# A change to a kernel

A Trainium2 kernel in Tile. Each change is traced through the code before it is run; then its result is given, and at the end why.

## The kernel

This version passes the check below. Parts that the changes do not touch are left out, as marked.

~~~python
from contextlib import ExitStack
import concourse.bass as bass
import concourse.tile as tile
from concourse import mybir
from concourse.masks import make_identity
from concourse._compat import with_exitstack
F32 = mybir.dt.float32
F16 = mybir.dt.float16
BF16 = mybir.dt.bfloat16
I32 = mybir.dt.int32
U16 = mybir.dt.uint16
AF = mybir.ActivationFunctionType
# ... lines 13 to 15 left out
def _bcast_rows(ap, n_part, width, offset=0):
    return bass.AP(tensor=ap.tensor, offset=ap.offset + offset, ap=[[0, n_part], [1, width]])
F32R = mybir.dt.float32r
N = 1250
T = 10
ROWS = [min(128, N - t * 128) for t in range(T)]
PE_ = 125
J = 3
GE = J * PE_
NG = 110
W = 16
NPAD = 1280
def general_arm(tc, out_ctx, x, src, dst, etype, ln_w, w_rel, w_root, conv_bias, wo, w_gat, a_gat, out,
                ident, ones, eps5, eps6, const, wt, xs_full, cnt_raw):
    nc = tc.nc
    ctx = out_ctx
    N, D = x.shape
    E = src.shape[0]
    F = w_root.shape[1]
    P = 125
    T = N // P
    NCH = E // P
    QP = 110
    J = NCH // QP
    U = 8
    KD = D // 128
# ... lines 42 to 44 left out
    FB = [(0, 128), (128, 256), (256, F)]
    xs = [t_[:P] for t_ in xs_full]
    cnt = cnt_raw.bitcast(U16)[:P, :T * 2 * N].rearrange("p (t r n) -> p t r n", t=T, r=2)
    lnw = const.tile([128, KD], F32, name="lnw_g")
    bias = const.tile([P, F], F32, name="bias_g")
    wpool_ctx = ExitStack()
    wo_p = wpool_ctx.enter_context(tc.tile_pool(name="wo_p", bufs=1, side="right"))
    wcat = [w[:, :3 * F] for w in wt]
    wo_sb = wo_p.tile([128, 3, D], F32, name="wo_g")
    with ExitStack() as ec:
        ep = ec.enter_context(tc.tile_pool(name="ep", bufs=1))
        eraw = ep.tile([QP, 3, J * P], I32, name="eraw")
        for i, (a, eng) in enumerate(((dst, nc.sync), (src, nc.scalar), (etype, nc.gpsimd))):
            eng.dma_start(eraw[:, i, :], a.rearrange("(q e) -> q e", q=QP))
        lnw_row = ep.tile([KD, 128], F32, name="lnw_row")
        nc.scalar.dma_start(lnw_row, ln_w.rearrange("(k p) -> k p", p=128))
        nc.scalar.dma_start(bias, _bcast_rows(conv_bias, P, F))
        for t in range(T):
            nc.sync.dma_start(xs[t], x[t * P:(t + 1) * P, :])
        for i, w in enumerate((w_root, w_rel[0], w_rel[1])):
            for k in range(KD):
                nc.scalar.dma_start(wcat[k][:, i * F:(i + 1) * F], w[k * 128:(k + 1) * 128, :])
        for i, (f0, f1) in enumerate(FB):
            nc.gpsimd.dma_start(wo_sb[:f1 - f0, i, :], wo[f0:f1, :])
# ... lines 69 to 71 left out
        nc.vector.scalar_tensor_tensor(
            ef[:, 0], eraw[:, 2, :].rearrange("q (j e) -> q j e", j=J), float(N), dstf,
            op0=ALU.mult, op1=ALU.add,
        )
        nc.vector.tensor_copy(ef[:, 1], eraw[:, 1, :].rearrange("q (j e) -> q j e", j=J))
        meta = ep.tile([P, NCH + U, 2], F32, name="meta")
        nc.vector.memset(meta[:, NCH:, :], -4.0 * N)
# ... lines 79 to 91 left out
        nc.vector.tensor_scalar(chunk_back, chunk_no, -1.0, float(NCH + 1), op0=ALU.mult, op1=ALU.add)
        lo = ep.tile([QP, J], F32, name="lo")
        nc.vector.tensor_reduce(lo, dstf, AX.X, ALU.min)
        nc.vector.tensor_scalar_add(lo, lo, -float(P))
        hi = ep.tile([QP, J], F32, name="hi")
        nc.vector.tensor_reduce(hi, dstf, AX.X, ALU.max)
        hit = ep.tile([QP, T, J], F32, name="hit")
        nc.vector.tensor_tensor(hit, first_node, lo[:, None, :].to_broadcast([QP, T, J]), ALU.is_gt)
        hit2 = ep.tile([QP, T, J], F32, name="hit2")
        nc.vector.tensor_tensor(hit2, first_node, hi[:, None, :].to_broadcast([QP, T, J]), ALU.is_le)
        nc.vector.tensor_mul(hit, hit, hit2)
        ends = ep.tile([QP, 2, T, J], F32, name="ends")
        for i, c in enumerate((chunk_back, chunk_no)):
            nc.vector.tensor_mul(ends[:, i], hit, c[:, None, :].to_broadcast([QP, T, J]))
        ends_q = ep.tile([QP, 2 * T], F32, name="ends_q")
        nc.vector.tensor_reduce(ends_q, ends.rearrange("q i t j -> q (i t) j"), AX.X, ALU.max)
        bounds = ep.tile([1, 2, T], I32, name="bounds")
        with tc.tile_pool(name="eps", bufs=2, space=PSUM) as eps:
            for i in range(2):
                for j in range(J):
                    pt = eps.tile([128, 128], F32, name="pt")
                    nc.tensor.transpose(pt[:P, :QP], ef[:, i, j, :], ident[:QP, :QP])
                    nc.vector.tensor_scalar_add(
                        meta[:, j:NCH:J, i], pt[:P, :QP], -float(N) if i == 0 else 0.0
# ... lines 116 to 124 left out
            nc.vector.tensor_scalar(ends_r[:, 0], ends_r[:, 0], -1.0, float(NCH), op0=ALU.mult, op1=ALU.add)
# ... lines 126 to 128 left out
            nc.tensor.transpose(pt[:, :KD], lnw_row, ident[:KD, :KD])
            nc.vector.tensor_copy(lnw, pt[:, :KD])
# ... lines 131 to 135 left out
        def add_zeros(acc, start):
            for r in range(2):
                for n, (c0, c1) in enumerate(SPLIT):
                    nc.tensor.matmul(acc[:, r, n, :c1 - c0], zeros[:, :128], zeros[:, :c1 - c0],
                                     start=start, stop=not start)
        for t in range(T):
# ... lines 142 to 145 left out
            with tc.For_i(begin, end, U) as c:
                cur = cur_p.tile([P, U, 2], F32, name="cur")
                nc.vector.tensor_copy(cur, meta[:, bass.ds(c, U), :])
                for u in range(U):
# ... lines 150 to 153 left out
                    for r in range(2):
                        for n, (c0, c1) in enumerate(SPLIT):
                            nc.tensor.matmul(acc[:, r, n, :c1 - c0], hot_d[:, r, :], hot_s[:, c0:c1],
                                             start=False, stop=False)
            add_zeros(acc, False)
            for n, (c0, c1) in enumerate(SPLIT):
                nc.vector.tensor_copy(cnt[:, t, 0, c0:c1], acc[:P, 0, n, :c1 - c0])
                nc.scalar.activation(cnt[:, t, 1, c0:c1], acc[:P, 1, n, :c1 - c0], AF.Copy)
    yh = ctx.enter_context(tc.tile_pool(name="yh", bufs=1))
    ps = ctx.enter_context(tc.tile_pool(name="ps", bufs=2, space=PSUM))
# ... lines 164 to 166 left out
    def norm_relu(work, xt):
# ... lines 168 to 173 left out
        nc.scalar.activation(rstd, mv[:, 1:2], AF.Sqrt, bias=eps5[:P], scale=1.0)
        nc.vector.reciprocal(rstd, rstd)
        nmr = small("nmr")
        nc.vector.scalar_tensor_tensor(nmr, mv[:, 0:1], -1.0, rstd, op0=ALU.mult, op1=ALU.mult)
        h = work.tile([P, D], F32, name="h")
        nc.scalar.activation(h, xt, AF.Relu, bias=nmr, scale=rstd)
        return h
    def transposed(work, h, scale):
        hT = work.tile([128, KD, P], F32, name="hT")
        for g in range(KD // 4):
# ... lines 184 to 188 left out
            if scale is None:
                nc.scalar.activation(o, pt[:, :, :P], AF.Copy)
            else:
                nc.vector.tensor_mul(
                    o, pt[:, :, :P], scale[:, 4 * g:4 * g + 4, None].to_broadcast([128, 4, P])
# ... lines 194 to 201 left out
    with tc.tile_pool(name="work1", bufs=1) as work:
        def norms(t, _):
            h = norm_relu(work, xs[t])
            sq = work.tile([P, D], F32, name="sq", bufs=1)
            ssq = small("ssq")
            nc.scalar.activation(sq, h, AF.Square, accum_out=ssq)
            rms = small("rms")
            nc.scalar.activation(rms, ssq, AF.Sqrt, bias=eps6[:P], scale=1.0 / D)
            nc.vector.reciprocal(rms, rms)
            nc.gpsimd.tensor_add(xs[t], xs[t], h)
# ... lines 212 to 215 left out
        def products(t, kept):
            hT, rms = kept
            py = ps.tile([P, 2, 512], F32, name="mm")
            for n in range(2):
                for k in range(KD):
                    nc.tensor.matmul(py[:, n, :HALF], hT[:, k, :], wcat[k][:, n * HALF:(n + 1) * HALF],
                                     start=(k == 0), stop=(k == KD - 1))
            y = yh.tile([P, WY], F32, name=f"y{t}", tag=f"yh{t}")
            ys[t] = y
            nc.vector.scalar_tensor_tensor(y[:, :F], py[:, 0, :F], rms, bias, op0=ALU.mult, op1=ALU.add)
            nc.vector.tensor_scalar(y[:, F:HALF], py[:, 0, F:HALF], rms, None, op0=ALU.mult)
            nc.scalar.activation(y[:, HALF:2 * F], py[:, 1, :2 * F - HALF], AF.Copy, scale=rms)
            nc.scalar.activation(y[:, 2 * F + 1:3 * F + 1], py[:, 1, 2 * F - HALF:HALF], AF.Copy, scale=rms)
# ... lines 229 to 231 left out
    wg = wt
    for k in range(KD):
        nc.sync.dma_start(wg[k], w_gat[k * 128:(k + 1) * 128, :])
    with tc.tile_pool(name="work2", bufs=1) as work:
        def by_src(t, _):
# ... lines 237 to 250 left out
        def means(t, both):
            pm = ps.tile([P, 2, 512], F32, name="mm")
            for r, cs in enumerate(both):
                for s in range(T):
                    nc.tensor.matmul(pm[:, r, :F + 1], cs[:, s, :],
                                     ys[s][:, F + r * (F + 1):F + (r + 1) * (F + 1)],
                                     start=(s == 0), stop=(s == T - 1))
            o = work.tile([P, F], F32, name="o")
            for r in range(2):
                inv = small("inv")
                nc.vector.tensor_scalar_max(inv, pm[:, r, F:F + 1], 1.0)
                nc.vector.reciprocal(inv, inv)
                nc.vector.scalar_tensor_tensor(o, pm[:, r, :F], inv, ys[t][:, :F] if r == 0 else o,
                                               op0=ALU.mult, op1=ALU.add)
            ex = work.tile([P, F], F32, name="ex", bufs=1)
            nc.vector.tensor_scalar_min(ex, o, 0.0)
            nc.scalar.activation(ex, ex, AF.Exp)
            nc.vector.tensor_scalar_add(ex, ex, -1.0)
            nc.vector.scalar_tensor_tensor(o, o, 0.0, ex, op0=ALU.max, op1=ALU.add)
            return o
        def way_back(t, o):
            pt = ps.tile([128, 4, 128], F32, name="tp", bufs=4)
            for i, (f0, f1) in enumerate(FB):
                nc.tensor.transpose(pt[:f1 - f0, i, :P], o[:, f0:f1], ident[:P, :P])
            oT = work.tile([128, 3, P], F32, name="oT", bufs=1)
            nc.vector.tensor_copy(oT[:, :2, :], pt[:, :2, :P])
            nc.vector.tensor_copy(oT[:F - 256, 2, :], pt[:F - 256, 2, :P])
            po = ps.tile([P, 2, 512], F32, name="mm")
            for n in range(2):
                for i, (f0, f1) in enumerate(FB):
                    nc.tensor.matmul(po[:, n, :], oT[:f1 - f0, i, :],
                                     wo_sb[:f1 - f0, i, n * 512:(n + 1) * 512],
                                     start=(i == 0), stop=(i == 2))
            nc.vector.tensor_add(xs[t], xs[t], po.rearrange("p a b -> p (a b)"))
        in_stages(by_src, means, way_back)
    hs = {}
    n_al = const.tile([P, T], F32, name="n_al")
    n_ar = const.tile([P, T], F32, name="n_ar")
    with tc.tile_pool(name="work3", bufs=1) as work:
        a_sb = work.tile([P, 2, D], F32, name="a_sb", bufs=1)
        nc.scalar.dma_start(a_sb.rearrange("p a d -> p (a d)"), _bcast_rows(a_gat, P, 2 * D))
        def product(t, hT):
            ph = ps.tile([P, 2, 512], F32, name="mm")
            for n in range(2):
                for k in range(KD):
                    nc.tensor.matmul(ph[:, n, :], hT[:, k, :], wg[k][:, n * 512:(n + 1) * 512],
                                     start=(k == 0), stop=(k == KD - 1))
            hg = yh.tile([P, D], F32, name=f"h{t}", tag=f"yh{t}")
            hs[t] = hg
            nc.scalar.activation(hg, ph.rearrange("p a b -> p (a b)"), AF.Copy)
            for i, acc in enumerate((n_al, n_ar)):
                scr = work.tile([P, D], F32, name="scr", bufs=1)
                nc.vector.scalar_tensor_tensor(scr, hg, -1.0, a_sb[:, i, :], op0=ALU.mult, op1=ALU.mult,
                                               accum_out=acc[:, t:t + 1])
        in_stages(lambda t, _: norm_relu(work, xs[t]), lambda t, h: transposed(work, h, None), product)
    wpool_ctx.close()
    with tc.tile_pool(name="work4", bufs=1) as work:
        rows = work.tile([P, T, P], F32, name="rows", bufs=1)
        for g0 in range(0, T, 4):
            n = min(4, T - g0)
            pt = ps.tile([128, 4, 128], F32, name="tp", bufs=4)
            for i in range(n):
                nc.tensor.transpose(pt[:P, i, :P], n_al[:, g0 + i:g0 + i + 1].to_broadcast([P, P]),
                                    ident[:P, :P])
            nc.vector.tensor_copy(rows[:, g0:g0 + n, :], pt[:P, :n, :P])
        def weights(s, _):
            cols = slice(s * P, (s + 1) * P)
            c = work.tile([P, T, P], F32, name="c")
            nc.vector.tensor_tensor(c, cnt[:, :, 0, cols], cnt[:, :, 1, cols], ALU.add)
            z = work.tile([P, T, P], F32, name="z")
            nc.vector.tensor_tensor(z, rows[:, s:s + 1, :].to_broadcast([P, T, P]),
                                    n_ar[:, :, None].to_broadcast([P, T, P]), ALU.add)
            nc.vector.scalar_tensor_tensor(z, z, 0.1, z, op0=ALU.mult, op1=ALU.min)
            nc.vector.scalar_tensor_tensor(z, c, 1e30, z, op0=ALU.mult, op1=ALU.min)
            nc.scalar.activation(z, z, AF.Exp)
            nc.vector.tensor_mul(c, c, z)
            return c
        def sums(s, c):
            pp = ps.tile([P, 2, 512], F32, name="mm")
            prs = ps.tile([128, 4, 128], F32, name="tp", bufs=4)
            for t in range(T):
                st, sp = t == 0, t == T - 1
                nc.tensor.matmul(prs[:P, 0, 0:1], c[:, t, :], ones[:P], start=st, stop=sp)
                for n in range(2):
                    nc.tensor.matmul(pp[:, n, :], c[:, t, :], hs[t][:, n * 512:(n + 1) * 512],
                                     start=st, stop=sp)
            inv = small("inv")
            nc.vector.tensor_scalar_add(inv, prs[:P, 0, 0:1], 1e-5)
            nc.vector.reciprocal(inv, inv)
            hp = work.tile([P, D], F32, name="hp")
            nc.vector.tensor_scalar(hp, pp.rearrange("p a b -> p (a b)"), inv, None, op0=ALU.mult)
            ex = work.tile([P, D], F32, name="ex")
            nc.vector.tensor_scalar_min(ex, hp, 0.0)
            nc.scalar.activation(ex, ex, AF.Exp)
            nc.vector.scalar_tensor_tensor(ex, ex, -1.0, xs[s], op0=ALU.add, op1=ALU.add)
            nc.vector.scalar_tensor_tensor(ex, hp, 0.0, ex, op0=ALU.max, op1=ALU.add)
            nc.sync.dma_start(out[s * P:(s + 1) * P, :], ex)
        in_stages(weights, sums)
def fast_arm(tc, ctx, w_root, conv_bias, wo, w_gat, a_gat, out,
             ident, eps5, eps6, lnw, const, wt, wcat, bias, xs, cnt_raw,
             meta, keys, lows, hot_ck, ck, bases, iota_lo, iota_key, iota_ck):
    nc = tc.nc
    D = w_gat.shape[0]
    F = w_root.shape[1]
    KD = D // 128
    HF = F // 2
    FB = [(0, 128), (128, 256)]
# ... lines 358 to 360 left out
    ps = ctx.enter_context(tc.tile_pool(name="ps", bufs=2, space=PSUM))
# ... lines 362 to 364 left out
    def bank(name, dtype=F32):
        return ps.tile([128, 4, 128], dtype, name=name, tag="tp", bufs=3)
    def own_bank(name):
        return ps.tile([128, 4, 128], F32, name=name, tag="own", bufs=1)
    def norm_relu(work, xt, n):
# ... lines 370 to 375 left out
        nc.scalar.activation(rstd[:n], mv[:n, 1:2], AF.Sqrt, bias=eps5[:n], scale=1.0)
        nc.vector.reciprocal(rstd[:n], rstd[:n])
        nmr = small("nmr")
        nc.vector.scalar_tensor_tensor(nmr[:n], mv[:n, 0:1], -1.0, rstd[:n], op0=ALU.mult, op1=ALU.mult)
        h = work.tile([128, D], F32, name="h")
        nc.scalar.activation(h[:n], xt[:n], AF.Relu, bias=nmr[:n], scale=rstd[:n])
        return h
    def transposed(work, h, n, turn):
        hT = work.tile([128, KD, 128], F32, name="hT", bufs=2)
        for g in range(KD // 4):
            pt = bank("tp")
# ... lines 387 to 396 left out
    with ExitStack() as c1:
        hot = c1.enter_context(tc.tile_pool(name="hot", bufs=5))
        work = c1.enter_context(tc.tile_pool(name="work1", bufs=2))
        c1.enter_context(tc.manual_schedule(
            engines={mybir.EngineType.PE, mybir.EngineType.DVE, mybir.EngineType.Activation}))
        los = {}
        def low_hots(q):
            los[q // 2] = hot.tile([PE_, 128, 2 * J], BF16, name="lo", bufs=2)
            nc.vector.tensor_tensor(
                los[q // 2], iota_lo,
                lows[:, q:q + 2, :].rearrange("p q j -> p (q j)")[:, None, :].to_broadcast([PE_, 128, 2 * J]),
                ALU.is_equal,
            )
        def carry_hots(q, q1):
            nc.vector.tensor_tensor(hot_ck[:, q:q1], iota_ck[:, None, :].to_broadcast([PE_, q1 - q, 2 * T]),
                                    ck[:, q:q1, None].to_broadcast([PE_, q1 - q, 2 * T]), ALU.is_equal)
        def chunks():
            for q in range(NG):
# ... lines 415 to 418 left out
                acc = (own_bank if q % 4 == 3 else bank)("acc").rearrange("p a b -> p (a b)")
                a3 = acc[:, :2 * T * W].rearrange("p (c w) -> p c w", w=W)
                if q:
                    last = los[(q - 1) // 2][:, :, ((q - 1) % 2) * J + J - 1]
                    carry = (a3[:, :, 0:1], last, hot_ck[:, q - 1, :, None])
                for j in range(J):
# ... lines 425 to 430 left out
                    if j == J - 1:
                        b = nc.values_load(bases[0:1, q:q + 1], engines=[mybir.EngineType.Activation],
# ... lines 433 to 436 left out
        def some(n):
            for _ in range(n):
                next(chunk, None)
        hs_, hTs, rmss, sts, mvs, rstds, pys, rests_ = {}, {}, {}, {}, {}, {}, {}, {}
        def statistics(t, i):
            n = ROWS[t]
            if i == 0:
                sts[t] = sm.tile([128, 2, 6], F32, name="st")
            nc.vector.bn_stats(sts[t][:n, i, :], xs[t][:n, i * 512:(i + 1) * 512])
            if i == 1:
                mvs[t] = mv = sm.tile([128, 2], F32, name="mv")
                nc.vector.bn_aggr(mv[:n], sts.pop(t)[:n])
                rstds[t] = rstd = small("rstd")
                nc.scalar.activation(rstd[:n], mv[:n, 1:2], AF.Sqrt, bias=eps5[:n], scale=1.0)
        def norm(t):
            n, mv, rstd = ROWS[t], mvs.pop(t), rstds.pop(t)
            nc.vector.reciprocal(rstd[:n], rstd[:n])
            nmr = small("nmr")
            nc.vector.scalar_tensor_tensor(nmr[:n], mv[:n, 0:1], -1.0, rstd[:n], op0=ALU.mult, op1=ALU.mult)
            hs_[t] = h = work.tile([128, D], F32, name="h")
            nc.scalar.activation(h[:n], xs[t][:n], AF.Relu, bias=nmr[:n], scale=rstd[:n])
        def square(t):
            n = ROWS[t]
            sq = work.tile([128, D], F32, name="sq", tag="rest", bufs=1)
            ssq = small("ssq")
            nc.scalar.activation(sq[:n], hs_[t][:n], AF.Square, accum_out=ssq[:n])
            rmss[t] = rms = small("rms")
            nc.scalar.activation(rms[:n], ssq[:n], AF.Sqrt, bias=eps6[:n], scale=1.0 / D)
        def turn(t, g):
            if g == 0:
                hTs[t] = work.tile([128, KD, 128], F32, name="hT", bufs=2), []
            n, pt = ROWS[t], bank("tp")
# ... lines 469 to 472 left out
        def scaled(t, g):
            n, (hT, pts) = ROWS[t], hTs[t]
            for i in range(4):
                k = 4 * g + i
                if g == 0:
                    nc.scalar.activation(hT[:, k, :n], pts[g][:, i, :n], AF.Copy, scale=lnw[:, k:k + 1])
                else:
                    nc.vector.tensor_scalar(hT[:, k, :n], pts[g][:, i, :n], lnw[:, k:k + 1], None, op0=ALU.mult)
        def residual(t):
            n = ROWS[t]
            nc.gpsimd.dma_start(xs[t][:n], hs_.pop(t)[:n], accum_op=ALU.add)
        def first_part(t):
            n, py = ROWS[t], pys[t]
# ... lines 486 to 490 left out
            nc.vector.scalar_tensor_tensor(
                y0[:n].rearrange("p (a b) -> p a b", a=2), py[:n, :, F:F + HF], rms[:n],
                bias[:n].rearrange("p (a b) -> p a b", a=2), op0=ALU.mult, op1=ALU.add,
            )
            nc.scalar.activation(yb[:n, 0, :, :F], py[:n, :, :F], AF.Copy, scale=rms[:n])
            nc.gpsimd.memset(yb[:n, 0, :, F:F + 1], 1.0)
        def second_part(t):
            n, py, yb, rms = ROWS[t], pys.pop(t), ybs[t], rmss.pop(t)
            rest = work.tile([128, D], F32, name="rest", tag="rest", bufs=1)[:, :2 * F].rearrange("p (r f) -> p r f", r=2)
            rests_[t] = rest
            nc.vector.scalar_tensor_tensor(rest[:n], py[:n, :, :F], rms[:n], yb[:n, 0, :, :F],
                                           op0=ALU.mult, op1=ALU.subtract)
            nc.scalar.activation(yb[:n, 1, :, :F], rest[:n], AF.Copy)
        def third_part(t):
            n, rest, yb = ROWS[t], rests_.pop(t), ybs[t]
            nc.vector.tensor_tensor(yb[:n, 2, :, :F], rest[:n], yb[:n, 1, :, :F], ALU.subtract)
# ... lines 507 to 510 left out
        norm(0)
# ... lines 512 to 514 left out
        scaled(0, 0)
        some(1)
        scaled(0, 1)
        done, ahead = 5, 5
        SK = 2 * KD
        for t in range(T):
            pys[t] = ps.tile([128, 2, 512], F32, name="mm")
            for i in range(SK):
                r, k = divmod(i, KD)
                if t:
                    if i == 3:
                        first_part(t - 1)
                    elif i == 7:
                        second_part(t - 1)
                    elif i == 10:
                        third_part(t - 1)
                if i == 6:
                    residual(t)
                if t == 0 and i in (1, 2):
                    statistics(1, i - 1)
                if t == 0 and i == 3:
                    norm(1)
                if t == 0 and i in (5, 7):
                    square(i // 6)
                if t + 2 < T:
                    if i in (6, 9):
                        statistics(t + 2, (i - 6) // 3)
                    elif i == 11:
                        norm(t + 2)
                    elif i == 13:
                        square(t + 2)
                if t + 1 < T:
                    if i in (8, 10):
                        turn(t + 1, i // 10)
                    elif i == 9:
                        scaled(t + 1, 0)
                    elif i == 12:
                        scaled(t + 1, 1)
                nc.tensor.matmul(pys[t][:ROWS[t], r, :F + HF], hTs[t][0][:, k, :ROWS[t]], wcat[k][:, r, :],
                                 start=(k == 0), stop=(k == KD - 1))
                want = min(NG * J, ahead + -(-(NG * J - ahead) * (t * SK + i + 1) // (T * SK - 6)))
                some(want - done)
                done = max(done, want)
        for part in (first_part, second_part, third_part):
            part(T - 1)
# ... lines 560 to 602 stand in the diff
                for s in range(3):
                    f = F + 1 if s == 0 else F
# ... lines 605 to 612 stand in the diff
            nc.vector.scalar_tensor_tensor(o[:n], pm[:n, r, :F], inv[:n], y0s[t][:n] if r == 0 else o[:n],
                                           op0=ALU.mult, op1=ALU.add)
# ... lines 615 to 632 stand in the diff
        nc.vector.tensor_copy(oT[:, :, :n], pt[:, :2, :n])
        rT = work.tile([128, 128], F32R, name="rT")
        copied[t] = nc.vector.tensor_copy(rT[:, :n], pt[:, 2, :n]).ins
        return oT, rT
    def way_back(t, turned_o):
        n = ROWS[t]
        oT, rT = turned_o
        po = ps.tile([128, 2, 512], F32, name="mm")
        for c in range(2):
            cs = slice(c * 512, (c + 1) * 512)
# ... lines 643 to 648 stand in the diff
    score = const.tile([128, 2, T], F32, name="score")
    nc.vector.memset(score, 0.0)
    n_al, n_ar = score[:, 0, :], score[:, 1, :]
    rows = meta[:, D + 2:D + 2 + T * 128].rearrange("p (t n) -> p t n", t=T)
    def three(name):
        pp = ps.tile([128, 2, 512], F32, name="mm")
        return pp, bank(name).rearrange("p a b -> p (a b)")
    def new_h(t):
        hg = yh.tile([128, D + 2], F32, name=f"h{t}", tag=f"yh{t}")
        hs[t] = hg
        return hg.rearrange("p (h c) -> p h c", h=2)
    def scores(t):
        n = ROWS[t]
        ends = hs[t].rearrange("p (h c) -> p h c", h=2)[:n, :, H]
        nc.vector.tensor_copy(score[:n, :, t], ends)
        nc.gpsimd.memset(hs[t][:n, H:H + 1], 1.0)
    def product(t, hT):
        n = ROWS[t]
        pp, p3 = three("p3")
        for i, (c0, c1) in enumerate(CUTS):
            o = pp[:n, i, :c1 - c0] if i < 2 else p3[:n, :c1 - c0]
            for k in range(KD):
                nc.tensor.matmul(o, hT[:, k, :n], wg[k][:, c0:c1], start=(k == 0), stop=(k == KD - 1))
        new_h(t)
        hg = hs[t]
        nc.scalar.activation(hg[:n, :684].rearrange("p (a b) -> p a b", a=2), pp[:n, :, :342], AF.Copy)
        nc.vector.tensor_copy(hg[:n, 684:], p3[:n, :342])
        scores(t)
    slots = [cnt[:, s, 0, :D + 2].bitcast(F32) for s in range(T)] + [meta[:, :H + 1], meta[:, H + 1:D + 2]]
    t1s, t2s, t4s = slots[0:4], slots[4:8], slots[8:12]
    KH = KD // 2
    w11, w12 = ([w2[k][:, i, :] for k in range(KH)] for i in range(2))
    w21, w22 = ([w2[KH + k][:, i, :] for k in range(KH)] for i in range(2))
    def weight_sums(k):
        nc.vector.tensor_tensor(t1s[k], w12[k], w11[k], ALU.subtract)
        nc.vector.tensor_tensor(t2s[k], w22[k], t1s[k], ALU.subtract)
        nc.vector.tensor_tensor(t4s[k], w21[k], t2s[k], ALU.subtract)
    def last_weight_sums():
        for k in range(KH):
            nc.vector.tensor_tensor(w12[k], w22[k], w12[k], ALU.subtract)
    pairs, units = {}, {}
    def turn_first(i):
        p = pairs[i] = dict(a1=turned("a1"))
        h = hs_.pop(2 * i)
        for g in range(2):
            pt = bank("tp")
# ... lines 695 to 701 left out
    def turn_second(i):
        p, n = pairs[i], ROWS[2 * i + 1]
        h = hs_.pop(2 * i + 1)
        p["p2"] = []
        for g in range(2):
            pt = bank("tp")
# ... lines 708 to 712 left out
        p["a2"] = turned("a2")
        nc.scalar.activation(p["a2"][:, 4:, :n], p["p2"][1][:, :, :n], AF.Copy)
        nc.vector.tensor_tensor(p["s1"][:, :, :n], p["p2"][0][:, :, :n], p["a2"][:, 4:, :n], ALU.add)
        nc.vector.tensor_tensor(p["s2"], p["s1"], p["a1"][:, :4, :], ALU.subtract)
    def rest_of_pair(i):
        p, n = pairs[i], ROWS[2 * i + 1]
        nc.vector.tensor_tensor(p["a2"][:, :4, :n], p["a1"][:, :4, :n], p["p2"][0][:, :, :n], ALU.subtract)
        p["s4"] = s4
        nc.vector.tensor_tensor(p["s4"], p["a1"][:, 4:, :], p["s2"], ALU.subtract)
    JS = [(0, 257), (257, H + 1)]
    def seventh(o, a, b, j, start):
        c0, c1 = JS[j]
        for k in range(KH):
            nc.tensor.matmul(o[:a.shape[2], :c1 - c0], a[:, k, :], b[k][:, c0:c1], start=(start and k == 0),
                             stop=(k == KH - 1), skip_group_check=not start)
    def unit(i, j):
        u = units[i, j] = {}
        u["x"] = ps.tile([128, 2, 512], F32, name="mm")
        u["c"] = slice(*JS[j])
# ... lines 732 to 739 left out
    def p2(i, j):
# ... lines 741 to 743 left out
        nc.vector.tensor_tensor(o, o, u["x"][:, 1, :u["m"]], ALU.add)
# ... lines 745 to 752 left out
    def p7(i, j):
        u, p, n = units[i, j], pairs[i], ROWS[2 * i + 1]
        seventh(u["x"][:, 0, :], p["a2"][:, :4, :n], w12, j, False)
        o = p["o"][1][:n, 1, u["c"]]
        nc.scalar.activation(o, u["x"][:n, 0, :u["m"]], AF.Copy)
        nc.vector.tensor_tensor(o, o, u["z"][:n, :u["m"]], ALU.add)
    def p4(i, j):
        u, p, n = units[i, j], pairs[i], ROWS[2 * i + 1]
        seventh(u["x"][:, 0, :], p["a2"][:, 4:, :n], t4s, j, False)
        nc.scalar.activation(p["o"][1][:n, 0, u["c"]], u["x"][:n, 0, :u["m"]], AF.Copy)
    def p3(i, j):
        u, p = units[i, j], pairs[i]
        seventh(u["z"], p["s4"], w22, j, False)
        o = p["o"][0][:, 1, u["c"]]
        nc.vector.tensor_tensor(o, o, u["z"][:, :u["m"]], ALU.add)
    def row(t):
        pt = bank("tp")
        nc.tensor.transpose(pt[:, 0, :], n_al[:, t:t + 1].to_broadcast([128, 128]), ident)
        nc.vector.tensor_copy(rows[:, t, :], pt[:, 0, :])
    def by_dst(s):
        tot = cnt[:, s, 0, :]
        nc.vector.tensor_tensor(tot, tot, cnt[:, s, 1, :], ALU.add)
        nc.sync.dma_start_transpose(cnt[:, s, 1, :].rearrange("p (t n) -> p t n", t=T), tot)
    zs = {}
    def weights(s, t0, t1):
        if s not in zs:
            zs[s] = long_tile("z").rearrange("p (t n) -> p t n", t=T)
        c = cnt[:, s, 1, :].rearrange("p (t n) -> p t n", t=T)[:, t0:t1]
        z = zs[s][:, t0:t1, :]
        nc.vector.tensor_tensor(z, rows[:, s:s + 1, :].to_broadcast([128, t1 - t0, 128]),
                                n_ar[:, t0:t1, None].to_broadcast([128, t1 - t0, 128]), ALU.add)
        nc.vector.scalar_tensor_tensor(z, z, 0.1, z, op0=ALU.mult, op1=ALU.min)
        nc.vector.scalar_tensor_tensor(z, c, 1e30, z, op0=ALU.mult, op1=ALU.min)
        nc.scalar.activation(z, z, AF.Exp)
        nc.vector.tensor_mul(z, c, z)
    def finish(s, inv, parts):
        n = ROWS[s]
        low, high = wt[s % 2], wt[2 + s % 2]
        for p, c0, c1 in parts:
            shape = dict(a=p.shape[1]) if len(p.shape) == 3 else None
            lo, hi = low[:n, c0:c1], high[:n, c0:c1]
            if shape:
                lo, hi = (v.rearrange("p (a b) -> p a b", **shape) for v in (lo, hi))
            nc.vector.tensor_scalar(lo, p, inv[:n], 0.0, op0=ALU.mult, op1=ALU.min)
            nc.scalar.activation(hi, p, AF.Relu, scale=inv[:n])
        lo, hi = low[:n, :D + 1], high[:n, :D + 1]
        low, high = (v[:n].rearrange("p (h c) -> p h c", h=2)[:, :, :H] for v in (low, high))
        nc.scalar.activation(lo, lo, AF.Exp)
# ... lines 801 to 815 stand in the diff
        def inverse(rowsum):
            inv = small("inv")
            nc.vector.tensor_scalar_add(inv[:n], rowsum, 1e-5)
            nc.vector.reciprocal(inv[:n], inv[:n])
            return inv
        if s < T - 1:
            pp, p3 = three("p3")
            for t in range(T):
                for i, (c0, c1) in enumerate(CUTS):
                    c1 = min(c1, D + 1)
                    o = pp[:n, i, :c1 - c0] if i < 2 else p3[:n, :c1 - c0]
                    nc.tensor.matmul(o, z[:ROWS[t], t, :n], hs[t][:ROWS[t], c0:c1], start=(t == 0),
# ... lines 828 to 864 stand in the diff
    with tc.issue_after(copied[T - 1]):
# ... lines 866 to 872 stand in the diff
    s12 = work.tile([128, 2, KH, 128], F32, name="s12", tag="wo4")
    s4 = long_tile("s4")[:, :KH * 128].rearrange("p (k n) -> p k n", k=KH)
    turn_first(1)
    norm(3)
    product(1, hTs.pop(1))
    last_weight_sums()
    turn_second(1)
    rest_of_pair(1)
    order = [(i, j) for i in range(1, T // 2) for j in range(2)]
    p1(*order[0])
    for (i, j), after in zip(order, order[1:] + [None]):
        p2(i, j)
        p6(i, j)
        if j == 1 and i + 1 < T // 2:
            norm(2 * i + 2)
            turn_first(i + 1)
            norm(2 * i + 3)
        p5(i, j)
        p7(i, j)
        if after:
            p1(*after)
            if j == 1:
                turn_second(i + 1)
        p4(i, j)
        p3(i, j)
        if j == 1:
            if after:
                rest_of_pair(i + 1)
            for t in (2 * i, 2 * i + 1):
                scores(t)
            for t in range(0 if i == 1 else 2 * i, 2 * i + 2):
                row(t)
            if i == T // 2 - 2:
                weights(0, 0, T - 2)
    weights(0, T - 2, T)
    weights(1, 0, T)
    for s in range(T):
        if s >= 1 and s + 1 < T:
            weights(s + 1, 0, T)
        sums(s)
@with_exitstack
def gnn_kernel(
    ctx: ExitStack,
    tc: tile.TileContext,
# ... lines 917 to 924 left out
    wo: bass.AP,
    w_gat: bass.AP,
    a_gat: bass.AP,
    out: bass.AP,
):
    nc = tc.nc
    D = x.shape[1]
    F = w_root.shape[1]
    HF = F // 2
    KD = D // 128
    assert x.shape[0] == N and NG * GE == src.shape[0] and HF * 2 == F
    const = ctx.enter_context(tc.tile_pool(name="const", bufs=1))
    big = ctx.enter_context(tc.tile_pool(name="big", bufs=1))
# ... lines 938 to 945 left out
    lnw = const.tile([128, KD], F32, name="lnw")
    nc.scalar.activation(lnw[:, 0:1], eps5, AF.Sqrt)
    bias = const.tile([128, F], F32, name="bias")
    meta = const.tile([128, 2376], F32, name="meta")
    parts, at = [], 0
    for size in (NG * J, NG * J // 2, NG * T, 3 * 128, T * W, T, NG, NG + 1):
        parts.append(meta[:PE_, at:at + size])
# ... lines 953 to 958 left out
    info = parts[7][0:1].bitcast(I32)
    xs = [big.tile([128, D], F32, name=f"x{t}", tag=f"x{t}") for t in range(T)]
    cnt_raw = big.tile([128, 2 * T * NPAD], F16, name="cnt")
    wt = [big.tile([128, D + 2], F32, name=f"w{k}") for k in range(KD)]
    wcat = [w[:, :3 * F].rearrange("p (r f) -> p r f", r=2) for w in wt]
    with ExitStack() as ec:
        ep = ec.enter_context(tc.tile_pool(name="ep", bufs=1))
        eps = ec.enter_context(tc.tile_pool(name="eps", bufs=2, space=PSUM))
        eraw = ep.tile([NG, 3, GE], I32, name="eraw")
        for i, (a, eng) in enumerate(((dst, nc.sync), (src, nc.scalar), (etype, nc.gpsimd))):
            eng.dma_start(eraw[:, i, :], a.rearrange("(q e) -> q e", q=NG))
        lnw_row = ep.tile([KD, 128], F32, name="lnw_row")
        nc.scalar.dma_start(lnw_row, ln_w.rearrange("(k p) -> k p", p=128))
        nc.scalar.dma_start(bias, _bcast_rows(conv_bias, 128, F))
        def load_x(t):
            nc.sync.dma_start(xs[t][:ROWS[t]], x[t * 128:t * 128 + ROWS[t], :])
        load_x(0)
        for k in range(KD):
            ks = slice(k * 128, (k + 1) * 128)
# ... lines 978 to 991 left out
        nc.vector.tensor_scalar(end, ident[:NG, NG - 1:NG], N - 4096.0, 4096.0, op0=ALU.mult, op1=ALU.add)
# ... lines 993 to 1000 left out
        last = ep.tile([NG, 1], F32, name="last")
        nc.vector.tensor_reduce(last, dstf, AX.X, ALU.max)
        last2 = ep.tile([NG, 1], F32, name="last2")
        nc.vector.tensor_reduce(last2, dstf[:, :GE - PE_], AX.X, ALU.max)
        after = ep.tile([NG, 1], F32, name="after")
        nc.vector.tensor_tensor(after, pn[:NG], end, ALU.add)
        step = ep.tile([NG, 1], F32, name="step")
        nc.vector.tensor_tensor(step, after, first, ALU.subtract)
        odd = ep.tile([NG, 1], F32, name="odd")
        nc.vector.tensor_scalar(odd, last, first, float(W), op0=ALU.subtract, op1=ALU.is_ge)
        nc.vector.scalar_tensor_tensor(odd, step, float(W), odd, op0=ALU.is_gt, op1=ALU.add)
        nc.vector.scalar_tensor_tensor(odd, last, after, odd, op0=ALU.is_gt, op1=ALU.add)
        nc.vector.scalar_tensor_tensor(odd, last2, after, odd, op0=ALU.is_ge, op1=ALU.add)
        pf = eps.tile([1, 128], F32, name="pf", bufs=1)
        nc.tensor.transpose(pf[:, :NG], first, ident[:NG, :NG])
        po = eps.tile([1, 1], F32, name="po", bufs=1)
        nc.tensor.matmul(po, odd, ones[:NG], start=True, stop=True)
# ... lines 1018 to 1020 left out
        nc.vector.tensor_tensor(info[:, NG:], po, info_f, ALU.add)
        tile_of = ep.tile([NG, GE], I32, name="tile_of")
        nc.vector.tensor_scalar(tile_of, eraw[:, 1, :], 7, None, op0=ALU.logical_shift_right)
        low_i = ep.tile([NG, GE], I32, name="low_i")
        nc.vector.tensor_scalar(low_i, eraw[:, 1, :], 127, None, op0=ALU.bitwise_and)
# ... lines 1026 to 1028 left out
        nc.vector.scalar_tensor_tensor(block, tile_of, 2.0, eraw[:, 2, :], op0=ALU.mult, op1=ALU.add)
        nc.vector.tensor_scalar(dstf, dstf, first, None, op0=ALU.subtract)
        key = ep.tile([NG, GE], F32, name="key")
        nc.vector.scalar_tensor_tensor(key, block, float(W), dstf, op0=ALU.mult, op1=ALU.add)
        nc.vector.tensor_scalar_add(block[:, GE - PE_:], block[:, GE - PE_:], 1.0)
        carry = ep.tile([NG, PE_], F32, name="carry")
        nc.vector.scalar_tensor_tensor(carry, dstf[:, GE - PE_:], step, block[:, GE - PE_:],
                                       op0=ALU.is_equal, op1=ALU.mult)
# ... lines 1037 to 1048 left out
        nc.tensor.transpose(pw[:, 0, :KD], lnw_row, ident[:KD, :KD])
        nc.scalar.activation(lnw, pw[:, 0, :KD], AF.Copy)
    n_odd = nc.values_load(info[0:1, NG:NG + 1], min_val=0, max_val=4 * NG + N)
    with tc.If(n_odd == 0) as which:
        with ExitStack() as arm:
            fast_arm(tc, arm, w_root, conv_bias, wo, w_gat, a_gat, out, ident, eps5, eps6, lnw, const,
                     wt, wcat, bias, xs, cnt_raw, meta, keys, lows, hot_ck, ck, info, iota_lo, iota_key, iota_ck)
    with which.Else():
        with ExitStack() as arm:
            general_arm(tc, arm, x, src, dst, etype, ln_w, w_rel, w_root, conv_bias, wo, w_gat, a_gat, out,
                        ident, ones, eps5, eps6, const, [w[:, :D] for w in wt], xs, cnt_raw)
# ... lines 1060 to 1062 left out
def kernel(**inputs):
# ... lines 1064 to 1070 left out
    for name in _INS:
        a = _np.ascontiguousarray(inputs[name])
        arrays[f"in_{name}_dram"] = a
        args.append(nc.dram_tensor(f"in_{name}_dram", a.shape, _mybir.dt.from_np(a.dtype), kind="ExternalInput").ap())
    for i, (shape, dtype) in enumerate(_OUTS):
        dt = _mybir.dt.from_np(_np.dtype(dtype))
        args.append(nc.dram_tensor(f"out_{i}_dram", shape, dt, kind="ExternalOutput").ap())
# ... lines 1078 to 1082 left out
~~~

## The check

Each version is built for the chip and then run in the instruction-level simulator with its race detector on. The run must end, and the outputs must be finite and agree with the reference within bounds. A version can fail by a data race, a semaphore race, a deadlock, NaN or inf, wrong values, a read of memory that it has not written, or a refusal by the build. The simulator fills memory that was never written with NaN and refuses most reads of bytes that still belong to an earlier tile. Tile gives a tile its slot at its first write; tiles of one tag take their slots in the order in which the code first writes them, while other ready work may be reordered; a deadlock over slots is found when the kernel is built. The race detector takes semaphore waits and drains, with what follows from them, as order. Queue order serves between TensorE's matmuls and transposes, except in the row-tile case below; on another engine it does not order a compute instruction's write after an earlier compute instruction's read, whatever the distance. It also counts as data races, when nothing orders them, two engines on one PSUM bank and 32-partition quadrant, reads included; two matmuls from different row tiles of one tiling mode into one bank and quadrant; and two Pool instructions in which different Q7 cores both read or both write the same 16 partitions, the cores being counted from each operand's start partition. A wait on an engine's compute instruction covers its earlier compute instructions. Most reads of SBUF or PSUM bytes last written under another tensor's name are refused, padding included.

## Change 1, to the kernel above

~~~diff
--- before.py
+++ after.py
@@ -560,43 +560,46 @@
     wg = wt
     H = D // 2
     w2 = [w.rearrange("p (h c) -> p h c", h=2) for w in wg]
-    for k in range(KD):
-        nc.sync.dma_start(w2[k][:, :, :H], w_gat[k * 128:(k + 1) * 128, :].rearrange("p (h c) -> p h c", h=2))
     work = ctx.enter_context(tc.tile_pool(name="work2", bufs=1))
     def long_tile(name):
         return work.tile([128, T * 128], F32, name=name, tag="z", bufs=2)
     def turned(name):
         return work.tile([128, KD, 128], F32, name=name, tag="hT", bufs=2)
     wo_of = [long_tile("wo")[:, :D], long_tile("wo")[:, :D]]
-    for (f0, f1), w in zip(FB, wo_of):
-        nc.scalar.dma_start(w, wo[f0:f1, :])
     FR = F - 256
     rest_w = work.tile([128, D], F32, name="rest_w", tag="h")
     nc.gpsimd.memset(rest_w, 0.0)
-    for i in range(4):
-        nc.scalar.dma_start(rest_w[32 * i:32 * i + FR], wo[256:F, :])
-    high_w = turned("high_w").rearrange("p k n -> p (k n)")
-    nc.vector.tensor_scalar(high_w.bitcast(I32), rest_w.bitcast(I32), -4096, None, op0=ALU.bitwise_and)
-    wo4 = work.tile([128, D], F32R, name="wo4")
-    nc.vector.tensor_copy(wo4, high_w)
-    for i in (1, 3):
-        p = slice(32 * i, 32 * i + 32)
-        nc.vector.tensor_tensor(wo4[p], rest_w[p], high_w[p], ALU.subtract)
     rests = [meta[:, D + 128 * i:D + 128 * i + 128].rearrange("p (a b) -> p a b", a=4) for i in range(2)]
     nc.gpsimd.memset(meta[:, D:D + 256], 0.0)
     os2 = [meta[:, 288 * i:288 * i + F] for i in range(2)]
     a_of = [turned("a").rearrange("p k n -> p (k n)") for _ in range(2)]
+    def load_weights(k):
+        nc.sync.dma_start(w2[k][:, :, :H], w_gat[k * 128:(k + 1) * 128, :].rearrange("p (h c) -> p h c", h=2))
     for i in range(2):
-        nc.scalar.dma_start(a_of[i], _bcast_rows(a_gat, 128, D, offset=i * D))
-    def score_columns(k):
-        for i in range(2):
-            scr = work.tile([128, D], F32, name="scr", tag="h")
-            nc.vector.scalar_tensor_tensor(scr.rearrange("p (h c) -> p h c", h=2), w2[k][:, :, :H], -1.0,
-                                           a_of[i].rearrange("p (h c) -> p h c", h=2), op0=ALU.mult,
-                                           op1=ALU.mult, accum_out=w2[k][:, i, H:])
+        nc.sync.dma_start(a_of[i], _bcast_rows(a_gat, 128, D, offset=i * D))
+    for k in range(2):
+        load_weights(k)
+    for (f0, f1), w in zip(FB, wo_of):
+        nc.sync.dma_start(w, wo[f0:f1, :])
+    for i in range(4):
+        nc.sync.dma_start(rest_w[32 * i:32 * i + FR], wo[256:F, :])
+    for k in range(2, KD):
+        load_weights(k)
+    spare = meta[:, D + 256:D + 256 + D]
+    high_w = spare
+    wo4 = work.tile([128, D], F32R, name="wo4")
+    def split_rest():
+        nc.vector.tensor_scalar(high_w.bitcast(I32), rest_w.bitcast(I32), -4096, None, op0=ALU.bitwise_and)
+        nc.vector.tensor_copy(wo4[:64], high_w[:64])
+        nc.vector.tensor_tensor(wo4[64:], rest_w[64:], high_w[64:], ALU.subtract)
+    def score_column(k, i):
+        nc.vector.scalar_tensor_tensor(spare.rearrange("p (h c) -> p h c", h=2), w2[k][:, :, :H], -1.0,
+                                       a_of[i].rearrange("p (h c) -> p h c", h=2), op0=ALU.mult,
+                                       op1=ALU.mult, accum_out=w2[k][:, i, H:])
     def means(t):
         n = ROWS[t]
         pm = ps.tile([128, 2, 512], F32, name="mm")
+        o = os2[t % 2]
         for r in range(2):
             for h in range(T):
                 k = ROWS[h]
@@ -605,8 +608,6 @@
                     nc.tensor.matmul(pm[:n, r, :f], cnt[:k, h, r, t * 128:t * 128 + n],
                                      ybs[h][:k, s, r, :f],
                                      start=(h == 0 and s == 0), stop=(h == T - 1 and s == 2))
-        o = os2[t % 2]
-        for r in range(2):
             inv = small("inv")
             nc.vector.tensor_scalar_max(inv[:n], pm[:n, r, F:F + 1], 1.0)
             nc.vector.reciprocal(inv[:n], inv[:n])
@@ -615,18 +616,22 @@
         ex = bias
         nc.vector.tensor_scalar_min(ex[:n], o[:n], 0.0)
         nc.scalar.activation(ex[:n], ex[:n], AF.Exp)
+        return o
+    def elu(t, o):
+        n = ROWS[t]
+        ex = bias
         nc.vector.tensor_scalar_add(ex[:n], ex[:n], -1.0)
         nc.vector.scalar_tensor_tensor(o[:n], o[:n], 0.0, ex[:n], op0=ALU.max, op1=ALU.add)
-        return o
+        r = rests[t % 2]
+        last = o[:n, None, 256:F].to_broadcast([n, 2, FR])
+        high, low = r[:n, 0::2, :FR], r[:n, 1::2, :FR]
+        nc.vector.tensor_scalar(high.bitcast(I32), last.bitcast(I32), -4096, None, op0=ALU.bitwise_and)
+        nc.vector.tensor_tensor(low, last, high, ALU.subtract)
     copied = {}
     def turn_back(t, o):
         n = ROWS[t]
         pt = bank("tp")
         r = rests[t % 2]
-        last = o[:n, None, 256:F].to_broadcast([n, 2, FR])
-        nc.vector.tensor_scalar(r[:n, :2, :FR].bitcast(I32), last.bitcast(I32), -4096, None,
-                                op0=ALU.bitwise_and)
-        nc.vector.tensor_tensor(r[:n, 2:, :FR], last, r[:n, :2, :FR], ALU.subtract)
         for i, a in enumerate((o[:n, :128], o[:n, 128:256], r[:n].rearrange("p a b -> p (a b)"))):
             nc.tensor.transpose(pt[:, i, :n], a, ident[:n, :n])
         oT = meta[:, 576:832].rearrange("p (a b) -> p a b", a=2)
@@ -643,6 +648,9 @@
             for i in range(2):
                 nc.tensor.matmul(po[:n, c, :], oT[:, i, :n], wo_of[i][:, cs], start=(i == 0), stop=False)
             nc.tensor.matmul(po[:n, c, :], rT[:, :n], wo4[:, cs], start=False, stop=True)
+        return po
+    def add_back(t, po):
+        n = ROWS[t]
         nc.vector.tensor_add(xs[t][:n], xs[t][:n], po[:n].rearrange("p a b -> p (a b)"))
     CUTS = [(0, 342), (342, 684), (684, D + 2)]
     hs = {}
@@ -801,15 +809,15 @@
         nc.gpsimd.tensor_add(high, high, xs[s][:n].rearrange("p (h c) -> p h c", h=2))
         nc.vector.scalar_tensor_tensor(lo, lo, -1.0, hi, op0=ALU.add, op1=ALU.add)
         nc.sync.dma_start(out[s * 128:s * 128 + n, :].rearrange("p (h c) -> p h c", h=2), low)
-    def finish_last(s, inv, p, h0, h1, c0, c1):
+    def finish_last(s, inv, p, h, c1):
         n = ROWS[s]
-        lo, hi = (w[:n].rearrange("p (h c) -> p h c", h=2)[:, h0:h1, c0:c1] for w in (wt[s % 2], wt[2 + s % 2]))
-        nc.vector.tensor_scalar(lo, p, inv[:n], 0.0, op0=ALU.mult, op1=ALU.min)
-        nc.scalar.activation(lo, lo, AF.Exp)
+        c = slice(0, c1) if c1 > H // 2 else slice(H - c1, H)
+        lo, hi, x = (w[:n].rearrange("p (h c) -> p h c", h=2)[:, h, c] for w in (wt[s % 2], wt[2 + s % 2], xs[s]))
+        nc.scalar.activation(lo, p, AF.Exp, scale=inv[:n])
         nc.vector.tensor_scalar(hi, p, inv[:n], 0.0, op0=ALU.mult, op1=ALU.max)
-        nc.vector.tensor_add(hi, hi, xs[s][:n].rearrange("p (h c) -> p h c", h=2)[:, h0:h1, c0:c1])
-        nc.vector.scalar_tensor_tensor(lo, lo, -1.0, hi, op0=ALU.add, op1=ALU.add)
-        nc.sync.dma_start(out[s * 128:s * 128 + n, :].rearrange("p (h c) -> p h c", h=2)[:, h0:h1, c0:c1], lo)
+        nc.vector.tensor_add(hi, hi, x)
+        nc.vector.scalar_tensor_tensor(lo, lo, 1.0, hi, op0=ALU.min, op1=ALU.add)
+        nc.sync.dma_start(out[s * 128:s * 128 + n, :].rearrange("p (h c) -> p h c", h=2)[:, h, c], lo)
     def sums(s):
         n = ROWS[s]
         z = zs.pop(s)
@@ -828,37 +836,48 @@
                                      stop=(t == T - 1))
             finish(s, inverse(pp[:n, 1, H - 342:H - 341]), [(pp[:n, :, :342], 0, 684), (p3[:n, :341], 684, D + 1)])
         else:
-            QH = 384
-            for i, (h0, h1, c0, c1) in enumerate([(1, 2, 0, QH), (0, 1, 0, QH), (0, 2, QH, H)]):
-                p = bank("p3").rearrange("p a b -> p (a b)")
-                o = p[:n, :QH + 1] if i == 0 else p[:n, :(h1 - h0) * (c1 - c0)]
+            nc.gpsimd.tensor_scalar_add(xs[s][:n], xs[s][:n], -1.0)
+            for i, (h0, c1) in enumerate([(1, 384), (0, H), (1, 128)]):
+                o = bank("p3").rearrange("p a b -> p (a b)")[:n, :c1 + (i == 0)]
                 for t in range(T):
-                    h = hs[t][:ROWS[t]]
-                    cols = h[:, H:H + 1 + QH] if i == 0 else h.rearrange("p (h c) -> p h c", h=2)[:, h0:h1, c0:c1]
-                    nc.tensor.matmul(o, z[:ROWS[t], t, :n], cols, start=(t == 0), stop=(t == T - 1))
+                    c = h0 * (H + 1) + (H - c1 if i == 2 else 0) - (i == 0)
+                    nc.tensor.matmul(o, z[:ROWS[t], t, :n], hs[t][:ROWS[t], c:c + o.shape[1]], start=(t == 0),
+                                     stop=(t == T - 1))
                 if i == 0:
                     inv = inverse(o[:, 0:1])
                     o = o[:, 1:]
-                finish_last(s, inv, o.rearrange("p (h c) -> p h c", h=h1 - h0), h0, h1, c0, c1)
+                finish_last(s, inv, o, h0, c1)
     os_, oTs, hTs = {}, {}, {}
     def norm(t):
         hs_[t] = norm_relu(work, xs[t], ROWS[t])
     def turn(t):
         hTs[t] = transposed(work, hs_.pop(t), ROWS[t], 0)
     hs_ = {}
-    for i in range(T):
-        os_[i] = means(i)
-        if 0 < i <= KD:
-            score_columns(i - 1)
-        if i >= 2:
-            way_back(i - 2, oTs.pop(i - 2))
-        if i >= 1:
-            oTs[i - 1] = turn_back(i - 1, os_.pop(i - 1))
-        if i == KD:
-            norm(0)
+    columns = [(k, i) for k in range(KD) for i in range(2)]
+    def some_columns(n):
+        for _ in range(n):
+            if columns:
+                score_column(*columns.pop(0))
+    with tc.manual_schedule(
+            engines={mybir.EngineType.PE, mybir.EngineType.DVE, mybir.EngineType.Activation}):
+        for i in range(T):
+            os_[i] = means(i)
+            if i >= 2:
+                po = way_back(i - 2, oTs.pop(i - 2))
+            some_columns(1)
+            elu(i, os_[i])
+            if i >= 1:
+                oTs[i - 1] = turn_back(i - 1, os_.pop(i - 1))
+            if i >= 2:
+                add_back(i - 2, po)
+            if i == 1:
+                split_rest()
+            else:
+                some_columns(2 if i == 0 else 1)
+        norm(0)
     turn(0)
     norm(1)
-    way_back(T - 2, oTs.pop(T - 2))
+    add_back(T - 2, way_back(T - 2, oTs.pop(T - 2)))
     oTs[T - 1] = turn_back(T - 1, os_.pop(T - 1))
     turn(1)
     norm(2)
@@ -866,7 +885,7 @@
         for s in range(T):
             by_dst(s)
     product(0, hTs.pop(0))
-    way_back(T - 1, oTs.pop(T - 1))
+    add_back(T - 1, way_back(T - 1, oTs.pop(T - 1)))
     with tc.issue_after(copied[T - 1]):
         for k in range(KH):
             weight_sums(k)
~~~

### Trace

1. Hunks in order.
- Setup: the DMAs of `w2`, `wo`, `rest_w` and `a_of` all go on `nc.sync`; `high_w` leaves tag "hT" and becomes `spare = meta[:, 1280:2304]` (D = 1024); `scr` (tag "h") is dropped and `score_column` writes `spare`.
- `split_rest`: `wo4` gets high values in partitions 0-63 and low values in 64-127.
- `means`: the DVE part moves inside the r loop, so it runs after each PSUM bank.
- `elu`: split off from `means`; it also writes `rests[t % 2]` with blocks interleaved.
- `turn_back`: loses the rest split. `way_back`: returns `po`; `add_back` does the addition.
- `finish_last`: new slices, Exp without a min, then a min with 1.
- `sums(T-1)`: a Pool `tensor_scalar_add` of -1 on `xs[9]`, and new column cuts.
- Main loop: under `manual_schedule` for PE, DVE and Activation.
- Tail: `add_back(way_back(...))`.

2. Layout of `meta` (2376 columns). With 3F ≤ 1026 and four blocks of 32, FR ≤ 32, so F ≤ 288. `os2` takes 0:576, `oT` 576:832, `rests` 1024:1280, `spare` 1280:2304. These are disjoint. Does `spare` cover live data? The parts have sizes 330, 165, 1100, 384, 160, 10, 110, 111, so `info` starts at 2259 and `spare` covers `bases[0:45]`, `ck`, the iotas and part of `hot_ck`. Those are read in stage 1 (chunks), which ends before the loop. The first `score_column` follows DVE reads of `pm(0)`, which follow matmuls on the last `ybs`; these come from Activation instructions of `second_part(T-1)`, issued after the last `values_load`. The activation after each `values_load` uses its value, and a wait on an engine's compute instruction covers its earlier compute instructions, so the bases are read before. The name is still `meta`. `rows` (1026:2306) is written much later, by DVE copies whose accesses Tile tracks.

3. `spare` as `high_w`. i = 0 runs columns (0,0), (0,1), (1,0); i = 1 runs (1,1), then `split_rest` writes all 128 partitions of `high_w` and reads them; i = 2 writes `spare` again. Is the later overwrite a race with the reads in `nc.vector.tensor_tensor(wo4[64:], rest_w[64:], high_w[64:], ...)`? All are DVE accesses to one tracked tile, for which Tile generates the dependency; `manual_schedule` names engine order, and stage 1 already runs under it. Start partitions of both inputs are 64, one quadrant.

4. Rest product. `rT` comes from `r[:n]` with blocks high, low, high, low. `wo4` blocks: high, high, low, low. The products are hh, lh, hl, ll: all four terms once. Old order was high, high, low, low against high, low, high, low, the same sum. Padding columns of `rests` come from the memset of 1024:1280, and padding rows of `rest_w` from its memset. Every byte of `wo4` is written.

5. Column count. KD = 8, so 16 columns. i = 0: 3; i = 1: 1, total 4; then 2 per trip: 6, 8, 10, 12, 14, 16 at i = 7. `if columns` guards the rest. Columns H and D+1 of each `w2[k]` are thus written before `product(0)` and `weight_sums`. `a_of` uses the two "hT" slots, and the first later use, `turn(0)`, comes after the last column; no slot cycle.

6. Loop order. Trip i = 2: `means(2)` writes `os2[0]`. Was it still needed? `turn_back(0)` ran at i = 1, yes before. `elu(2)` writes `rests[0]`, whose reader was the same `turn_back(0)`. PE then runs `way_back(0)`, reading `oT` and `rT`, and only then `turn_back(1)` refills them. Last trip i = 9: `way_back(7)`, `turn_back(8)`; tail: `way_back(8)`, `turn_back(9)`, `way_back(9)`. Each reads the right tile. `ex = bias` is written and exponentiated by `means(i)` and consumed in `elu(i)` before `means(i+1)`.

7. PSUM slots. "mm" has 2 slots of two banks. Trip 2: `pm(2)` in A, `po(0)` in B, released by `add_back(0)`; trip 3: `pm(3)` in A after the DVE reads of `pm(2)`, `po(1)` in B. DVE order puts `add_back(0)` before trip 3. Could a fixed order hang? At i = 1 DVE waits for `rest_w`, whose DMAs sit on sync behind `a_of`, two weights and `wo`; those wait only on stage-1 work and Pool memsets. At i = 0 column (1,0) needs weight 1, also early on sync. `wo4` is ready before PE reaches `way_back(0)`. No cycle shows. In `means`, DVE reads bank r = 0 while PE fills r = 1: different banks.

8. Tag "h": `rest_w` is first written by the memset, last read in `split_rest`; then `norm(0)` takes the slot. No `scr` stands between.

9. `sums(9)`, n = 98. i = 0: c = 513 - 1 = 512, width 385: the ones column, then half 1 columns 0:384. i = 1: c = 0, width 512, exactly one bank. i = 2: c = 513 + 384 = 897, width 128, ending at 1025. `finish_last` slices: c1 = 384 and 512 give `slice(0, c1)`; 128 gives 384:512. The 1024 output columns are covered once, and shapes agree.

10. `finish_last` value: min(exp(hp), 1) + max(hp, 0) + (x - 1) equals elu(hp) + x. Does Exp overflow? It needs hp above about 88; hp is a nonnegative-weighted average of projected features, so modest values are expected, though `setup_inputs` is not printed. Activation and DVE both read the bank `o`; the tile dependency serializes them.

11. The Pool add on `xs[9]` is SBUF to SBUF, legal by the Trainium skill, which bars GPSIMD from PSUM. It follows `add_back(9)` and the norm reads through tracked dependencies, and both operands start at partition 0, so each core touches its own partitions. Its Pool neighbour in `finish(8)` touches `wt[2]` and reads `xs[8]`, another tensor.

12. Weighing: the riskiest new access is `spare`, shared by `score_column` and `high_w` over old `meta` parts; stage-1 readers end before the first column, and `split_rest` consumes its values before i = 2. The leftover doubt is Exp without a clamp and the manual order of three engines. The forecast is a pass.

Verdict before the run: it passes the check (chance of passing: 83 in 100).

### Result

The version passed the check. It also gave the right result on a Trainium2 chip.

## Why change 1 passed

A near version deadlocked:

~~~text
DeadlockException: Deadlock detected!
Tile scr_3502 (needed by I-3503, InstTensorScalarPtr from kernel.py::596) is waiting for a slot of tag 'h' of pool 'work2' (bufs=1); all of that tag's slots are held by rest_w_3404.
If the tiles on a line above must be live at the same time, raise bufs= for their tag or give some of them another tag.
  line 1097, in kernel: with _tile.TileContext(nc) as tc:
~~~

From that version to this one:

~~~diff
--- before.py
+++ after.py
@@ -586,5 +586,6 @@
     for k in range(2, KD):
         load_weights(k)
-    high_w = turned("high_w").rearrange("p k n -> p (k n)")
+    spare = meta[:, D + 256:D + 256 + D]
+    high_w = spare
     wo4 = work.tile([128, D], F32R, name="wo4")
     def split_rest():
@@ -593,6 +594,5 @@
         nc.vector.tensor_tensor(wo4[64:], rest_w[64:], high_w[64:], ALU.subtract)
     def score_column(k, i):
-        scr = work.tile([128, D], F32, name="scr", tag="h")
-        nc.vector.scalar_tensor_tensor(scr.rearrange("p (h c) -> p h c", h=2), w2[k][:, :, :H], -1.0,
+        nc.vector.scalar_tensor_tensor(spare.rearrange("p (h c) -> p h c", h=2), w2[k][:, :, :H], -1.0,
                                        a_of[i].rearrange("p (h c) -> p h c", h=2), op0=ALU.mult,
                                        op1=ALU.mult, accum_out=w2[k][:, i, H:])
~~~

The change put PE, DVE and Activation under `manual_schedule`, so DVE runs `some_columns` in trip 0 before `split_rest` in trip 1. The place most easily broken is pool tag "h" (one slot): `rest_w` takes it at its memset and must keep it until `split_rest` reads it.

In the near version `score_column` wrote `scr`, also tag "h". Its first write, in trip 0, waited for the slot. The slot is freed only after `split_rest`, which stands behind that write in the fixed DVE order. The message names this pair: `scr_3502` needed by I-3503, slot held by `rest_w_3404`.

In this version `score_column` writes `spare`, a view of `meta` that asks for no slot. `high_w = spare` likely avoids a second cycle (not run alone): as a third "hT" tile in two slots, it would be first written in trip 1 while `a_of` holds both until the fifteenth column in trip 7.

In the passing kernel before the change, no `manual_schedule` covered these lines, and `wo4` was made from `rest_w` ahead of any `scr` in code order.

The deciding rule comes from the message and the check's text: a tile gets its slot at first write, and a cycle over slots is found at the build. The near version gave no program; this one also ran right on the chip.

The trace in hindsight. The forecast was right. Step 8 decided it: between `rest_w` and `norm(0)` no `scr` asks for tag "h". Step 5 supports it: 16 columns are done by trip 7 (3 + 1 + 6 × 2), so `a_of` frees both "hT" slots before `turn(0)`. Step 3 orders the reuse of `spare`.



Step 2 rests partly on left-out lines of `chunks` and of the `meta` views, and step 10 guesses at the size of `hp` because `setup_inputs` is not printed. For this input the reuse of `meta` raised no race and the outputs were finite. The finite outputs alone do not show the size of `hp`: on the chip the `min` with 1.0 after the Exp would cut an inf to 1. The doubt in step 7 about the manual order is settled too, since the build found no cycle.

To carry over. When a change fixes the order of an engine with `manual_schedule`, list for each tag the first write of every tile and the last use of the tile holding the slot, and check that the last use comes earlier in that order. Scratch placed in an existing tile needs no slot, but its old readers must be finished.
